# A change to a kernel

A Trainium2 kernel in raw Bass. Each change is traced through the code before it is run; then its result is given, and at the end why.

## The inputs

The reference program's inputs, by name, type and shape:

~~~text
L0_attn_hidden_states: float32 [32, 256, 128]
L0_attn_rel_pos: float32 [1]
L0_attn_Wq: float32 [128, 128]
L0_attn_Wk: float32 [128, 128]
L0_attn_Wv: float32 [128, 128]
L0_attn_Wo: float32 [128, 128]
L0_ffn_w_router: float32 [16, 128]
L0_ffn_gate_up_proj: float32 [16, 128, 512]
L0_ffn_down_proj: float32 [16, 256, 128]
L0_ffn_w_gate: float32 [256, 128]
L0_ffn_w_up: float32 [256, 128]
L0_ffn_w_down: float32 [128, 256]
L1_attn_Wq: float32 [128, 128]
L1_attn_bq: float32 [128]
L1_attn_Wk: float32 [128, 128]
L1_attn_bk: float32 [128]
L1_attn_Wv: float32 [128, 128]
L1_attn_bv: float32 [128]
L1_attn_Wo: float32 [128, 128]
L1_attn_bo: float32 [128]
L1_ffn_attention_mask: float32 [4, 1, 512, 512]
L1_ffn_position_ids: int32 [4, 512]
L1_ffn_router_w: float32 [128, 1]
L1_ffn_router_b: float32 [1]
L1_ffn_wq: float32 [128, 128]
L1_ffn_wk: float32 [128, 128]
L1_ffn_wv: float32 [128, 128]
L1_ffn_wo: float32 [128, 128]
L1_ffn_w1: float32 [128, 512]
L1_ffn_w2: float32 [512, 128]
L1_ffn_ln1: float32 [128]
L1_ffn_ln2: float32 [128]
~~~

## The kernel

This version passes the check below. Parts that the changes do not touch are left out, as marked.

~~~python
from contextlib import ExitStack
import numpy as np
import concourse.bass as bass
from concourse import mybir
F32 = mybir.dt.float32
BF16 = mybir.dt.bfloat16
I32 = mybir.dt.int32
U32 = mybir.dt.uint32
ALU = mybir.AluOpType
ACT = mybir.ActivationFunctionType
AX = mybir.AxisListType
P = 128
B, S, D = 32, 256, 128
TPS = S // P
NT = B * TPS
LN_EPS = 1e-5
RH, RD = 8, D // 8
RPAD = 32
RT = P // RPAD
PAR = RPAD // RD
NE = 16
# ... lines 22 to 24 left out
def after(engine, sem, count):
    if isinstance(count, int) and count <= 0:
        return
    engine.wait_ge(sem, count)
# ... lines 29 to 31 left out
def pipeline(engine, steps, n, first):
    def written(it):
        for step, lag in steps:
            if 0 <= it - lag < n:
                step(it - lag, (it - lag) % 2, (it - lag) // 2)
    for it in range(first):
        written(it)
    with engine.Fori(first // 2, n // 2) as k:
        for turn in range(2):
            for step, lag in steps:
                c = turn - lag
                step(k * 2 + c, c % 2, k + c // 2)
    for it in range(n, n + 1 + max(lag for _, lag in steps)):
        written(it)
FIRST = 8
X_PARTS = (1, 4, 8, B)
# ... lines 48 to 57 left out
    def sbuf(self, name, shape, dtype=F32):
        return self.ctx.enter_context(self.nc.sbuf_tensor(name, shape, dtype))
    def psum(self, name, shape, dtype=F32):
        return self.ctx.enter_context(self.nc.psum_tensor(name, shape, dtype))
    def sem(self, name):
        self.sems.append(self.nc.alloc_semaphore(name))
        return self.sems[-1]
def retention_phase(nc, w, keep):
    with Memory(nc) as m:
        x_sb, h2_all, h2T_all, logits_all = keep["x"], keep["h2"], keep["h2T"], keep["logits"]
        ident = keep["ident"]
# ... lines 69 to 71 left out
        wo = m.sbuf("r_wo", [P, D])
# ... lines 73 to 78 left out
        half = m.sbuf("r_half", [P, TPS])
        eps = m.sbuf("r_eps", [P, TPS])
        zeros = m.sbuf("r_zeros", [P, TPS])
# ... lines 82 to 93 left out
        hT = m.sbuf("r_hT", [P, 2, S])
        qT = m.sbuf("r_qT", [P, 2, PAR, S])
        kT = m.sbuf("r_kT", [P, 2, S])
        v_pad = m.sbuf("r_v_pad", [P, 2, TPS, RT, PAR * PAR, RD])
# ... lines 98 to 102 left out
        oT = m.sbuf("r_oT", [P, 2, S])
# ... lines 104 to 121 left out
        hT_copied = m.sem("r_hT_copied")
# ... lines 123 to 126 left out
        v_copied = m.sem("r_v_copied")
# ... lines 128 to 135 left out
        oT_copied = m.sem("r_oT_copied")
        y_done = m.sem("r_y_done")
# ... lines 138 to 156 left out
        v_own = lambda p, tiles: v_pad[:, p, tiles, :, 0:PAR * PAR:PAR * PAR - 1]
        block = m.ctx.enter_context(nc.Block())
        @block.sync
        def _(sp):
            for part, end in enumerate(X_PARTS):
                tiles = slice(TPS * X_PARTS[part - 1] if part else 0, TPS * end)
# ... lines 163 to 214 left out
        def _(dve):
# ... lines 216 to 240 left out
            def decay_scores(tile):
                def step(s, p, r):
                    if isinstance(s, int) and s == 0 and tile == 0:
                        dve.wait_ge(loaded_late, LOADED_LATE)
                    after(dve, score_sum, RT * s + tile + 1)
                    if tile == 0:
                        after(dve, oT_sum, s - 1)
                    own = decay[:, tile * PAR:(tile + 1) * PAR].unsqueeze(1).to_broadcast([P, TPS, PAR, P])
                    nc.vector.tensor_tensor(score[:, p, tile], ps_score[tile][:], own, ALU.mult).then_inc(score_done, 1)
                return step
            def residual(s, p, r):
                after(dve, y_done, s + 1)
                tiles = x_sb[:, bass.ds(s * TPS, TPS), :]
# ... lines 254 to 270 left out
        def _(act):
# ... lines 272 to 277 left out
            def norm(s, p, h, rstd, shift, done):
# ... lines 279 to 306 left out
            def copy_oT(s, p, r):
                after(act, oT_sum, s + 1)
                after(act, y_done, s - 1)
                nc.scalar.copy(oT[:, p], ps_turns[:, 1]).then_inc(oT_copied, 1)
            def copy_hT(s, p, r):
# ... lines 312 to 327 left out
        def _(pe):
# ... lines 329 to 347 left out
            def sum_state(s, p, r):
                after(pe, k_tok_done, s + 1)
                after(pe, v_copied, s + 1)
                nc.tensor.matmul(ps_kv[:, 3], k_tok[:, p], v_own(p, 0), start=True, stop=True).then_inc(state_sum, 1)
# ... lines 352 to 362 left out
            def sum_values(s, p, r):
# ... lines 364 to 368 left out
                nc.tensor.matmul(ps_turns[:, 1, P:], state[:, p], q_late[:, p], start=True, stop=False,
                                 skip_group_check=True)
# ... lines 371 to 379 left out
            def output(s, p, r):
# ... lines 381 to 386 left out
                ins.then_inc(y_done, 1)
# ... lines 388 to 416 left out
def pad_heads(wo, size):
    groups = D // size * RPAD // P
    padded = np.zeros((groups, P // RPAD, RPAD, D), wo.dtype)
# ... lines 420 to 431 left out
def mixture_phase(nc, w, keep):
    with Memory(nc) as m:
        x_sb, h2_all, h2T_all, logits = keep["x"], keep["h2"], keep["h2T"], keep["logits"]
        ident, w_up = keep["ident"], keep["expert_up"]
        sorted_in, sorted_out = keep["sorted_in"], keep["sorted_out"]
        before = m.sbuf("m_before", [P, P])
# ... lines 438 to 453 left out
        tiles = m.sbuf("m_tiles", [P, NE])
# ... lines 455 to 503 left out
            for to, name in ((before, "before"), (rank, "rank"), (tile_no, "tile_no"), (shared_up, "shared_up"),
                             (shared_down, "shared_down")):
# ... lines 506 to 542 left out
        def _(dve):
# ... lines 544 to 584 left out
            def scale(s, p, r):
                some = h2_all[:, bass.ds(s * TPS, TPS), :]
                nc.vector.tensor_tensor(some, some, score[:, bass.ds(s * TPS, TPS)].unsqueeze(2)
                                        .to_broadcast([P, TPS, D]), ALU.mult).then_inc(scaled, 1)
# ... lines 589 to 598 left out
            def gated(s, p, r):
                after(dve, gate_done, s + 1)
                after(dve, down_done, s - 1)
                nc.vector.tensor_tensor(hidden[:, p], gate[:, p], bank[2 + p].rearrange("p (f s) -> p f s", f=EB),
                                        ALU.mult).then_inc(hidden_done, 1)
            def add_shared(s, p, r):
                after(dve, down_done, s + 1)
                some = x_sb[:, bass.ds(s * TPS, TPS), :]
                nc.vector.tensor_tensor(some, some, bank[4 + p][:, 0:S].rearrange("p (t d) -> p t d", t=TPS),
                                        ALU.add).then_inc(shared_added, 1)
# ... lines 609 to 621 left out
        def _(act):
# ... lines 623 to 631 left out
            def copy_xeT(t, p, r):
                after(act, xeT_done, t + 1)
                after(act, up_e_done, t - 1)
                nc.scalar.copy(xeT[:, p], bank[6 + p][:, 0:PAIR * P].rearrange("p (j s) -> p j s", j=PAIR)).then_inc(xeT_copied, 1)
# ... lines 636 to 639 left out
            def copy_ye(t, p, r):
                after(act, ye_done, t + 1)
                after(act, stored[p], 16 * r)
                nc.scalar.copy(ye[:, p], bank[5][:, 0:PAIR * D].rearrange("p (j d) -> p j d", j=PAIR)).then_inc(ye_copied, 1)
            pipeline(act, [(copy_xeT, 2), (copy_ye, 6), (gate_of_e, 2)], NX // PAIR, 10)
        @block.tensor
        def _(pe):
# ... lines 647 to 683 left out
            def read_experts(use):
                def step(t, p, r):
                    _, experts[use] = nc.values_load_multi_w_load_instructions(
                        expert_i[0:1, bass.ds(t * PAIR, PAIR)], engines=[mybir.EngineType.PE], min_val=0, max_val=NE - 1)
# ... lines 688 to 719 left out
AH, AD = 16, D // 16
HALVES = 2
HH = AH // HALVES
PARTS = 3
PAIRS = PARTS * PARTS
QK_ROWS = PAIRS * AD
EXP_ROWS = QK_ROWS + PARTS
UNIT = 4
M_UNITS = AH // UNIT * TPS
# ... lines 729 to 734 stand in the diff
    SLOT_OF["me"[_i % 2], _i // 2] = 1 if _i == 2 * M_UNITS - 1 else _i % 3
def last_user(kind, slot, at):
    for back in range(1, 2 * M_UNITS + 1):
        i = at - back
        j = i % (2 * M_UNITS)
        if "me"[j % 2] == kind and SLOT_OF[kind, j // 2] == slot:
            return (0 if i >= 0 else 1), j // 2
    raise ValueError(slot)
def twice(half_factor, n):
    return n * half_factor * 2
def after_most(engine, sem, count, most):
    after(engine, sem, min(count, most) if isinstance(count, int) else count)
def attention_phase(nc, w, keep, out):
    with Memory(nc) as m:
        x_sb, given = keep["x"], keep["h2"]
        ident = keep["ident"]
        gathered = keep["gathered"]
        late = keep["late"]
        wq, wk, wv, wo = late["a_wq"], late["a_wk"], late["a_wv"], late["a_wo"]
        bq, bk, bv, bo, router = late["a_bq"], late["a_bk"], late["a_bv"], late["a_bo"], late["d_rw"]
        bq_scaled = m.sbuf("a_bq_scaled", [P, 1])
        ident_b = m.sbuf("a_ident_b", [P, P], BF16)
        zeros = m.sbuf("a_zeros", [P, 1])
# ... lines 758 to 767 left out
        hT = m.sbuf("a_hT", [P, 2, S])
        qk = m.sbuf("a_qk", [P, 2, 2, S])
        rest = m.sbuf("a_rest", [P, 2, S])
        part = m.sbuf("a_part", [P, 2, 2, PARTS, S], BF16)
        SLOTS = 2 * PARTS + PARTS - 1
        part_dram = nc.dram_tensor("part_dram", (2, HALVES, SLOTS, AD, HH, S), BF16, kind="Internal").ap()
# ... lines 774 to 789 stand in the diff
        minus_mean3 = m.sbuf("e_minus_mean", [P, TPS])
        rstd3 = m.sbuf("e_rstd", [P, 2, TPS])
        shift3 = m.sbuf("e_shift", [P, 2, TPS])
# ... lines 793 to 796 left out
        slots = [m.psum(f"a_slot{i}", [P, UNIT, S]) for i in range(3)]
        ps_o = m.psum("a_ps_o", [P, 2, S])
        ps_misc = m.psum("a_ps_misc", [P, 512])
        preset = m.sem("a_preset")
        preset_v = m.sem("a_preset_v")
# ... lines 802 to 811 left out
        hT_copied = m.sem("a_hT_copied")
        qk_done = m.sem("a_qk_done")
        qk_copied = m.sem("a_qk_copied")
        v_done = m.sem("a_v_done")
        v_copied = m.sem("a_v_copied")
        v_padded = m.sem("a_v_padded")
        bias_sum = m.sem("a_bias_sum")
# ... lines 819 to 825 left out
        maxT_copied = m.sem("a_maxT_copied")
        max_in = [[m.sem(f"a_max_in{i}{j}") for j in range(2)] for i in range(2)]
        e_filled = m.sem("a_e_filled")
# ... lines 829 to 839 stand in the diff
        stats3_done = m.sem("e_stats_done")
        ve3_done = m.sem("e_ve_done")
        rstd3_done = m.sem("e_rstd_done")
        shift3_done = m.sem("e_shift_done")
        h3_done = m.sem("e_h_done")
        product_done = m.sem("e_product_done")
        w_done = m.sem("e_w_done")
        out_done = m.sem("e_out_done")
# ... lines 848 to 853 stand in the diff
        @block.sync
        def _(sp):
            sp.wait_ge(preset, 4)
            for p in range(2):
                for half in range(HALVES):
                    sp.dma_start(k_stack[QK_ROWS:EXP_ROWS, p, half], ones_b[:]).then_inc(ones_in, 16)
            def store_parts(s, p, r):
# ... lines 861 to 870 left out
            def fill(half):
                def step(s, p, r):
                    after(sp, e_filled, ((s - 2) * 4 + 2 * half + 2) * (M_UNITS // 8) * 2)
                    after(sp, part_stored[p][half], twice(16, r + 1))
                    sp.dma_start(q_stack[0:QK_ROWS, p, half],
                                 part_dram[p, half, 0:PARTS].rearrange("a d h s -> (a d) (h s)").unsqueeze(1)
                                 .to_broadcast([PARTS * AD, PARTS, HH * S])).then_inc(filled[p][half], 16)
                    sp.dma_start(k_stack[0:QK_ROWS, p, half],
                                 bass.AP(part_dram.tensor, part_dram[p, half, PARTS].offset,
                                         [[HH * S, PARTS * AD], [AD * HH * S, PARTS], [1, HH * S]])
                                 ).then_inc(filled[p][half], 16)
                return step
            def give_max(half):
                def step(s, p, r):
# ... lines 885 to 890 stand in the diff
                sp.dma_start(by_token(keep["x_rows"], s), x_sb[:, bass.ds(s * TPS, TPS), :]).then_inc(x_stored[p], 16)
# ... lines 892 to 902 stand in the diff
                    sp.wait_ge(max_in[p][half], 16 * B // 2)
        @block.gpsimd
        def _(pool):
            nc.gpsimd.memset(half_pow[:], -0.5).then_inc(preset, 1)
            nc.gpsimd.memset(eps[:], LN_EPS).then_inc(preset, 1)
            nc.gpsimd.memset(zeros[:], 0.0).then_inc(preset, 1)
            nc.gpsimd.memset(ones_b[:], 1.0).then_inc(preset, 1)
            pool.wait_ge(preset, 4)
            pool.wait_ge(preset_v, 3)
            def add_given(s, p, r):
                if isinstance(s, int) and s < ROUNDS:
                    for n, tiles in enumerate(GATHERS):
                        if s * TPS <= tiles[-1] and (tiles[0] < (s + 1) * TPS or s == ROUNDS - 1):
                            pool.wait_ge(gathered[n], 16 * len(tiles))
                some = x_sb[:, bass.ds(s * TPS, TPS), :]
                nc.gpsimd.tensor_tensor(some, some, given[:, bass.ds(s * TPS, TPS), :], ALU.add).then_inc(added, 1)
# ... lines 919 to 923 left out
            def inv_std_of(s, p, stats_done, mv, ve, minus_mean, ve_done, rstd, rstd_done, shift, shift_done, used):
                after(pool, stats_done, s + 1)
                after(pool, rstd_done, s)
                nc.gpsimd.tensor_tensor(ve[:], mv[:, p, :, 1], eps[:], ALU.add).then_inc(ve_done, 1)
# ... lines 928 to 934 left out
                nc.gpsimd.tensor_tensor(shift[:, p], minus_mean[:], rstd[:, p], ALU.mult).then_inc(shift_done, 1)
# ... lines 936 to 940 left out
            def split(steps, at, value, left, high, mid, low, shape):
# ... lines 942 to 953 left out
            def split_max(half):
                def step(s, p, r):
                    after(pool, m_read, M_UNITS * s + (half + 1) * M_UNITS // 2)
                    after(pool, maxT_done, HALVES * (s - 1) + half + 1)
                    split(max_step, 8 * s + 4 * half, neg_max[:, p, half], max_rest[:], max_part[:, half, :, 0],
                          max_part[:, half, :, 1], max_part[:, half, :, 2], [P, TPS, HH])
                return step
# ... lines 961 to 969 stand in the diff
                after(pool, w_done, s - 1)
                nc.gpsimd.tensor_tensor(product[:, p], h3[:, p], router[:].unsqueeze(1).to_broadcast([P, TPS, D]),
                                        ALU.mult).then_inc(product_done, 1)
                after(pool, out_stored[p], 16 * r)
                nc.gpsimd.tensor_tensor(x_plus_h[:, p], x_sb[:, bass.ds(s * TPS, TPS), :], h3[:, p], ALU.add
# ... lines 975 to 978 left out
            pipeline(pool, [(gather_more, 0), (split_max(1), 4), (add_given, 0), (split_qk, 2), (bias, 2), (inv_std3, 7),
                           (pad_v, 3), (split_max(0), 3), (inv_std, 0), (weigh, 7)], B, ROUNDS)
        @block.vector
# ... lines 982 to 988 stand in the diff
            nc.vector.tensor_scalar(bq_scaled[:], bq[:], SCALE, None, ALU.mult).then_inc(preset_v, 1)
            def given_added(s, p, r):
                after(dve, added, s + 1)
            def stats_of(s, p, r):
                for t in range(TPS):
                    nc.vector.bn_stats(stats[:, p, t], x_sb[:, s * TPS + t, :]).then_inc(stats_part, 1)
            def settle(s, p, r):
                after(dve, stats_part, TPS * (s + 1))
            def moments(s, p, r):
# ... lines 998 to 1000 left out
            def maximum(j):
                half, t, g = j // 4, j % 4 // 2, j % 2
                def step(s, p, r):
                    after(dve, m_filled, M_UNITS * s + j + 1)
                    if j % 4 == 0:
                        after(dve, max_step, 8 * (s - 2) + 4 * half + 4)
# ... lines 1007 to 1024 stand in the diff
                some = x_sb[:, bass.ds(s * TPS, TPS), :]
                nc.vector.tensor_tensor(some, some, ps_misc[:, 0:S].rearrange("p (t d) -> p t d", t=TPS), ALU.add
                                        ).then_inc(y_added, 1)
            def y_is_added(s, p, r):
                after(dve, y_added, s + 1)
            def stats3_of(s, p, r):
# ... lines 1031 to 1036 stand in the diff
                    ins = nc.vector.bn_aggr(mv3[:, p, t], stats3[:, p, t])
                ins.then_inc(stats3_done, 1)
# ... lines 1039 to 1048 stand in the diff
            nc.scalar.preload_act_table(ACT.Exp)
            def copy_hT(s, p, r):
                after(act, hT_done, s + 1)
                after(act, v_done, s - 1)
                nc.scalar.copy(hT[:, p], ps_misc[:, 0:S]).then_inc(hT_copied, 1)
            def copy_v(s, p, r):
                after(act, v_done, s + 1)
                after(act, v_padded, s - 1)
                nc.scalar.copy(v_tok[:, p], ps_misc[:, 0:S].rearrange("p (t d) -> p t d", t=TPS)).then_inc(v_copied, 1)
            def norm(s, p, r):
# ... lines 1059 to 1064 left out
            def copy_qk(s, p, r):
# ... lines 1066 to 1068 left out
                nc.scalar.activation(qk[:, p, 1], ps_misc[:, S:], ACT.Identity, bias=bk[:]).then_inc(qk_copied, 1)
            def copy_maxT(half):
                def step(s, p, r):
                    after(act, maxT_done, HALVES * s + half + 1)
                    after(act, max_in[1 - p][half], 16 * (r + p))
                    nc.scalar.copy(max_T[:, half], ps_misc[:].bitcast(BF16)[0:PARTS * HH, 0:S]).then_inc(maxT_copied, 1)
                return step
            def exponential(j):
                def step(s, p, r):
                    after(act, e_filled, M_UNITS * s + j + 1)
# ... lines 1079 to 1094 stand in the diff
                for t in range(TPS):
                    ins = nc.scalar.activation(h3[:, p, t], x_sb[:, s * TPS + t, :], ACT.Identity,
# ... lines 1097 to 1108 stand in the diff
                slot, at = SLOT_OF[kind, j], 2 * j + (kind == "e")
                s_m, s_e = (s, s - 1) if kind == "m" else (s + 1, s)
                back, unit = last_user("m", slot, at)
                after_most(pe, m_read, M_UNITS * (s_m - back) + unit + 1, ALL_M)
                back, unit = last_user("e", slot, at)
                after_most(pe, e_read, M_UNITS * (s_e - back) + unit + 1, ALL_E)
            def for_maximum(j):
                half, t, g = j // 4, j % 4 // 2, j % 2
                def step(s, p, r):
                    if j % 4 == 0:
                        after(pe, filled[p][half], 16 * FILLS * (r + 1))
                    free_slot("m", j, s)
                    for q in range(UNIT):
                        head = g * UNIT + q
                        ins = nc.tensor.matmul(slots[SLOT_OF["m", j]][:, q],
                                               q_stack[0:QK_ROWS, p, half, head, t * P:(t + 1) * P],
                                               k_stack[0:QK_ROWS, p, half, head], start=True, stop=True)
                    ins.then_inc(m_filled, 1)
                return step
            def for_exponential(j):
                half, g, t = j // 4, j % 4 // 2, j % 2
                def step(s, p, r):
                    if j % 4 == 0:
                        after(pe, max_in[p][half], 16 * (r + 1))
                    free_slot("e", j, s)
                    for q in range(UNIT):
                        head = g * UNIT + q
                        ins = nc.tensor.matmul(slots[SLOT_OF["e", j]][:, q],
                                               k_stack[0:EXP_ROWS, p, half, head, t * P:(t + 1) * P],
                                               q_stack[0:EXP_ROWS, p, half, head], start=True, stop=True)
                    ins.then_inc(e_filled, 1)
                return step
            def values(g):
# ... lines 1142 to 1161 stand in the diff
                for n, (_, other_lag, read, per, which) in enumerate(TURNS):
                    if isinstance(s, int) or n == (at - 1) % len(TURNS):
                        other = s + lag - other_lag - (1 if n >= at else 0)
                        if isinstance(s, int):
                            if other < 0:
                                continue
                            other = min(other, B - 1)
                        after(pe, read, per * other + which + 1)
            def transpose_h(s, p, r):
                after(pe, h_done, s + 1)
                misc_free("hT", s)
                for t in range(TPS):
                    ins = nc.tensor.transpose(ps_misc[:, t * P:(t + 1) * P], h[:, p, t], ident[:])
                ins.then_inc(hT_done, 1)
            def transpose_max(half):
                def step(s, p, r):
                    after(pe, max_step, 8 * s + 4 * half + 4)
                    misc_free(f"max{half}", s)
                    for t in range(TPS):
                        ins = nc.tensor.transpose(ps_misc[:].bitcast(BF16)[0:PARTS * HH, t * P:(t + 1) * P],
# ... lines 1182 to 1197 stand in the diff
                nc.tensor.matmul(ps_misc[:, 0:S], wq[:], hT[:, p], start=True, stop=True)
                nc.tensor.matmul(ps_misc[:, S:], wk[:], hT[:, p], start=True, stop=True).then_inc(qk_done, 1)
            def project_v(s, p, r):
                misc_free("v", s)
                for t in range(TPS):
# ... lines 1203 to 1230 stand in the diff
HG = 4
# ... lines 1232 to 1238 stand in the diff
IDS = 4
RMS_EPS = 1e-6
TWO_PI = 2 * np.pi
C1 = 6.28125
C2 = float(np.float32(np.round((TWO_PI - C1) * 2.0 ** 21) / 2.0 ** 21))
C3 = float(TWO_PI - C1 - C2)
ROUND = 1.5 * 2.0 ** 23
def routed_phase(nc, w, keep, out):
    with Memory(nc) as m:
        work, w_tok = keep["h2"], keep["w_tok"]
        ident = keep["ident"]
# ... lines 1250 to 1290 left out
        qk = m.sbuf("d_qk", [P, G, 2 * AH, AD])
        swapped = m.sbuf("d_swapped", [P, G, 2 * AH, AD])
        v_pad = m.sbuf("d_v_pad", [P, G, AH, APAD])
# ... lines 1294 to 1299 left out
        oT = m.sbuf("d_oT", [P, 2, AG, P])
# ... lines 1301 to 1324 left out
        v_copied = m.sem("d_v_copied")
# ... lines 1326 to 1339 left out
        oT_done = m.sem("d_oT_done")
        oT_copied = m.sem("d_oT_copied")
        y_done = m.sem("d_y_done")
# ... lines 1343 to 1355 left out
        def normalise(engine, half):
            some = prob[:, halves[half], :, 0:K]
            return engine.tensor_tensor(some, some, total[:, halves[half]].unsqueeze(3).to_broadcast([P, HG, AH, K]),
                                        ALU.mult)
# ... lines 1360 to 1363 left out
        def spread_k(engine, wait, g, done):
            wait.wait_ge(qkT_copied, g + 1)
            after(wait, score_done, g - SPREADS + 1)
            engine.tensor_tensor(k_spread[:, g % SPREADS],
                                 kT[:, g].rearrange("p (b j) -> p b j", b=GB).unsqueeze(2).to_broadcast([P, GB, AH, SEL]),
                                 t["d_own_head"][:].unsqueeze(1).unsqueeze(3).to_broadcast([P, GB, AH, SEL]),
                                 ALU.mult).then_inc(done, 1)
# ... lines 1371 to 1376 left out
        def _(pool):
            nc.gpsimd.memset(half_pow[:], -0.5).then_inc(preset, 1)
            nc.gpsimd.memset(ones[:], 1.0).then_inc(preset, 1)
            nc.gpsimd.memset(v_pad[:], 0.0).then_inc(preset, 1)
# ... lines 1381 to 1400 left out
            normalise(nc.gpsimd, 1).then_inc(normed, 1)
# ... lines 1402 to 1406 left out
        def _(dve):
# ... lines 1408 to 1424 left out
            v.tensor_tensor(spread_i[:], top_i[:].unsqueeze(1).to_broadcast([B, B, SEL]),
                            ident[0:B, 0:B].unsqueeze(2).to_broadcast([B, B, SEL]), ALU.mult).then_inc(top_done, 1)
# ... lines 1427 to 1445 left out
            v.tensor_scalar(ms[:], mv_sel[:, :, 1], LN_EPS, None, ALU.add).then_inc(ms_done, 1)
# ... lines 1447 to 1451 left out
            def mean_square(x):
                chained(v.tensor_tensor(square[:], x[:], x[:], ALU.mult))
                chained(v.tensor_reduce(ms[:], square[:], AX.X, ALU.add))
                v.tensor_scalar(ms[:], ms[:], 1.0 / D, RMS_EPS, ALU.mult, ALU.add).then_inc(ms_done, 1)
            by_token = lambda a: a[:].unsqueeze(2).to_broadcast([P, G, D])
            mean_square(h_sel)
            dve.wait_ge(rstd_done, 2)
            v.tensor_tensor(xn[:], h_sel[:], by_token(rstd), ALU.mult).then_inc(xn_done, 1)
# ... lines 1460 to 1477 left out
            for half in range(2):
                gs = slice(half * HG, (half + 1) * HG)
                dve.wait_ge(qkv_done, (half + 1) * HG)
                dve.wait_ge(v_copied, (half + 1) * HG)
# ... lines 1482 to 1490 left out
                v.tensor_tensor(qk[:, gs], qk[:, gs], swapped[:, gs], ALU.add).then_inc(roped, 1)
# ... lines 1492 to 1503 left out
            for half, gs in enumerate(halves):
# ... lines 1505 to 1509 left out
                else:
                    v.reciprocal(total[:, gs], total[:, gs]).then_inc(total_done, 1)
# ... lines 1512 to 1521 left out
            dve.wait_ge(y_done, G)
            x1 = xn
            v.tensor_tensor(x1[:], h_sel[:], ps[:, :, 0:D], ALU.add).then_inc(x1_done, 1)
# ... lines 1525 to 1529 left out
            v.tensor_tensor(square[:], x1[:], by_token(rstd), ALU.mult).then_inc(xn_done, 1)
            for gs in halves:
# ... lines 1532 to 1534 left out
                v.tensor_tensor(square[:, gs], xn[:, gs], x_sel[:, gs], ALU.add).then_inc(result_done, 1)
        @block.scalar
        def _(act):
# ... lines 1538 to 1541 left out
            for g in range(G):
                act.wait_ge(qkv_done, g + 1)
                nc.scalar.copy(v_pad[:, g, :, 0:AD], ps[:, g, 2 * D:3 * D].rearrange("p (h e) -> p h e", h=AH)
                               ).then_inc(v_copied, 1)
# ... lines 1546 to 1550 left out
            for g in range(G):
                act.wait_ge(qkT_done, g + 1)
                nc.scalar.mul(qT[:, g], ps[:, g, 0:P], AD ** -0.5)
                nc.scalar.copy(kT[:, g], ps[:, g, P:2 * P]).then_inc(qkT_copied, 1)
            for g in range(G):
                act.wait_ge(maskT_done, g + 1)
                nc.scalar.copy(mask_T[:, g].rearrange("p c i -> p (c i)"), ps[:, g, 0:S]).then_inc(maskT_copied, 1)
            for g in range(G):
                act.wait_ge(mask_done, g + 1)
                nc.scalar.copy(mask[:, g], ps[:, g, 0:SEL]).then_inc(mask_read, 1)
# ... lines 1561 to 1564 left out
            for g in range(G):
                act.wait_ge(oT_done, g + 1)
                after(act, y_done, g - 1)
                nc.scalar.copy(oT[:, g % 2].rearrange("p a i -> p (a i)"), ps[:, g]).then_inc(oT_copied, 1)
# ... lines 1569 to 1577 left out
        def _(pe):
# ... lines 1579 to 1595 left out
            def transpose_xn(n, xn):
                pe.wait_ge(xn_done, n + 1)
                for g in range(G):
                    nc.tensor.transpose(ps[:, g, 0:P], xn[:, g], ident[:]).then_inc(xnT_done, 1)
# ... lines 1600 to 1631 left out
            def transpose_and_output(g):
                pe.wait_ge(oT_copied, g + 1)
                for a in range(AG):
                    ins = nc.tensor.matmul(ps[:, g, 0:D], oT[:, g % 2, a], t["d_wo"][:, a], start=a == 0, stop=a == AG - 1)
                ins.then_inc(y_done, 1)
            for g in range(G):
# ... lines 1638 to 1642 left out
                ins.then_inc(oT_done, 1)
# ... lines 1644 to 1671 left out
        internal = lambda name, rows: nc.dram_tensor(name, (rows, D), F32, kind="Internal").ap()
# ... lines 1673 to 1683 left out
def layouts(inputs):
    a0 = {k[8:]: v for k, v in inputs.items() if k.startswith("L0_attn_")}
    f0 = {k[7:]: v for k, v in inputs.items() if k.startswith("L0_ffn_")}
    a1 = {k[8:]: v for k, v in inputs.items() if k.startswith("L1_attn_")}
    f1 = {k[7:]: v for k, v in inputs.items() if k.startswith("L1_ffn_")}
    on_all = lambda v: np.broadcast_to(v[None], (P,) + v.shape)
    w = {**constants(), **constants2(), **constants4(),
         "x": a0["hidden_states"].reshape(NT, P, D).transpose(1, 0, 2),
         "r_wq": a0["Wq"], "r_wk": a0["Wk"], "r_wv": a0["Wv"], "r_wo": a0["Wo"],
         "router": f0["w_router"].T, "eu": f0["gate_up_proj"].transpose(1, 0, 2),
# ... lines 1694 to 1702 stand in the diff
         "d_ln1": f1["ln1"][:, None], "d_ln2": f1["ln2"][:, None],
         "d_position": f1["position_ids"][:, :S].reshape(IDS * S, 1),
         "d_mask": f1["attention_mask"][:, 0, :S, :S].reshape(IDS * S, S)}
    return {name: np.ascontiguousarray(a) for name, a in w.items()}
# ... lines 1707 to 1718 left out
~~~

## The check

Each version is built for the chip and then run in the instruction-level simulator with its race detector on. The run must end, and the outputs must be finite and agree with the reference within bounds. A version can fail by a data race, a semaphore race, a deadlock, NaN or inf, wrong values, a read of memory that it has not written, or a refusal by the build. The simulator fills memory that was never written with NaN and refuses most reads of bytes that still belong to an earlier tile.

## Change 1, to the kernel above

~~~diff
--- before.py
+++ after.py
@@ -729,6 +729,8 @@
 PT_RING = 4
 APAD = 32
 AG = AH // 4
+SHARE = 2
+APART = APAD // SHARE
 ROUNDS = 14
 SLOT_OF = {}
 for _i in range(2 * M_UNITS):
@@ -774,16 +776,18 @@
         q_stack = m.sbuf("a_q_stack", [P, 2, HALVES, HH, S], BF16)
         k_stack = m.sbuf("a_k_stack", [P, 2, HALVES, HH, S], BF16)
         v_tok = m.sbuf("a_v_tok", [P, 2, TPS, D])
-        v_pad = m.sbuf("a_v_pad", [P, 2, TPS, AH, APAD])
+        v_pad = m.sbuf("a_v_pad", [P, 2, TPS, AH // SHARE, SHARE * SHARE, APART])
         neg_max = m.sbuf("a_neg_max", [P, 2, HALVES, TPS, HH])
         max_rest = m.sbuf("a_max_rest", [P, TPS, HH])
         max_part = m.sbuf("a_max_part", [P, HALVES, TPS, PARTS, HH], BF16)
         max_T = m.sbuf("a_max_T", [PARTS * HH, HALVES, S], BF16)
         pT = m.sbuf("a_pT", [P, PT_RING, UNIT, S])
-        oT_pad = m.sbuf("a_oT_pad", [P, AG, S])
-        inv_sum = m.sbuf("a_inv_sum", [P, TPS, AH])
-        o_tok = m.sbuf("a_o_tok", [P, 2, TPS, AH, AD])
-        oT = m.sbuf("a_oT", [P, 2, S])
+        o_sums = m.sbuf("a_o_sums", [P, 2, HALVES, S])
+        SUMS = HALVES * S // APART
+        o_inv = m.sbuf("a_o_inv", [P, 2, SUMS])
+        inv_dram = nc.dram_tensor("inv_dram", (2, P // APART, HALVES * S), F32, kind="Internal").ap()
+        o_scale = m.sbuf("a_o_scale", [P, 2, HALVES, S])
+        oT = m.sbuf("a_oT", [P, 2, HALVES, S])
         stats3 = m.sbuf("e_stats", [P, 2, TPS, 6])
         mv3 = m.sbuf("e_mv", [P, 2, TPS, 2])
         ve3 = m.sbuf("e_ve", [P, TPS])
@@ -829,11 +833,11 @@
         e_read = m.sem("a_e_read")
         o_done = m.sem("a_o_done")
         o_copied = m.sem("a_o_copied")
-        otok_done = m.sem("a_otok_done")
+        sums_in = [m.sem(f"a_sums_in{i}") for i in range(2)]
         inv_done = m.sem("a_inv_done")
-        otok_copied = m.sem("a_otok_copied")
+        inv_stored = [m.sem(f"a_inv_stored{i}") for i in range(2)]
+        scale_in = [m.sem(f"a_scale_in{i}") for i in range(2)]
         oT_done = m.sem("a_oT_done")
-        oT_copied = m.sem("a_oT_copied")
         y_done = m.sem("a_y_done")
         y_added = m.sem("a_y_added")
         stats3_part = m.sem("e_stats_part")
@@ -848,6 +852,7 @@
         x_stored = [m.sem(f"e_x_stored{i}") for i in range(2)]
         out_stored = [m.sem(f"e_out_stored{i}") for i in range(2)]
         FILLS = 2
+        v_own = lambda tiles: tiles[:, :, 0:SHARE * SHARE:SHARE * SHARE - 1]
         ALL_M, ALL_E = M_UNITS * B, M_UNITS * B
         SCALE = AD ** -0.5
         block = m.ctx.enter_context(nc.Block())
@@ -885,6 +890,19 @@
                     after(sp, maxT_copied, HALVES * s + half + 1)
                     sp.dma_start(q_stack[QK_ROWS:EXP_ROWS, p, half], max_T[:, half]).then_inc(max_in[p][half], 16)
                 return step
+            def collect_sums(s, p, r):
+                after(sp, o_copied, s + 1)
+                size = 2 * HALVES * S
+                sp.dma_start(o_inv[:, p], bass.AP(o_sums[:].tensor, o_sums[AD:, p].offset,
+                                                  [[size * APART, P // APART], [SUMS, APART], [1, SUMS]])
+                             ).then_inc(sums_in[p], 16)
+            def store_inv(s, p, r):
+                after(sp, inv_done, s + 1)
+                sp.dma_start(inv_dram[p].rearrange("k (i n) -> (k i) n", n=SUMS), o_inv[:, p]).then_inc(inv_stored[p], 16)
+            def spread_inv(s, p, r):
+                after(sp, inv_stored[p], twice(8, r + 1))
+                sp.dma_start(o_scale[:, p], inv_dram[p].unsqueeze(1).to_broadcast([P // APART, APART, HALVES * S])
+                             ).then_inc(scale_in[p], 16)
             by_token = lambda rows, s: rows[bass.ds(s * S, S), :].rearrange("(t p) d -> p t d", p=P)
             def store_x(s, p, r):
                 after(sp, y_added, s + 1)
@@ -892,11 +910,12 @@
             def store_out(s, p, r):
                 after(sp, out_done, s + 1)
                 sp.dma_start(by_token(out, s), x_plus_h[:, p]).then_inc(out_stored[p], 16)
-            pipeline(sp, [(fill(1), 3), (store_x, 8), (give_max(1), 4), (store_parts, 2),
-                           (fill(0), 2), (give_max(0), 3), (store_out, 8)], B, ROUNDS)
+            pipeline(sp, [(fill(1), 3), (store_x, 8), (spread_inv, 6), (give_max(1), 4), (collect_sums, 5), (store_parts, 2),
+                           (fill(0), 2), (give_max(0), 3), (store_inv, 5), (store_out, 8)], B, ROUNDS)
             for p in range(2):
                 sp.wait_ge(x_stored[p], 16 * B // 2)
                 sp.wait_ge(out_stored[p], 16 * B // 2)
+                sp.wait_ge(scale_in[p], 16 * B // 2)
             for p in range(2):
                 for half in range(HALVES):
                     sp.wait_ge(filled[p][half], 16 * FILLS * B // 2)
@@ -961,9 +980,9 @@
             def pad_v(s, p, r):
                 after(pool, v_copied, s + 1)
                 after(pool, o_done, AG * (s - 1))
-                nc.gpsimd.tensor_tensor(v_pad[:, p, :, :, 0:AD].rearrange("p t h e -> p (t h) e"),
-                                        v_tok[:, p].rearrange("p t (h e) -> p (t h) e", h=AH),
-                                        zeros[:].unsqueeze(1).to_broadcast([P, TPS * AH, AD]), ALU.add
+                nc.gpsimd.tensor_tensor(v_own(v_pad[:, p].rearrange("p t j a e -> p (t j) a e"))[..., 0:AD],
+                                        v_tok[:, p].rearrange("p t (j a e) -> p (t j) a e", a=SHARE, e=AD),
+                                        zeros[:].unsqueeze(1).unsqueeze(1).to_broadcast([P, TPS * AH // SHARE, SHARE, AD]), ALU.add
                                         ).then_inc(v_padded, 1)
             def weigh(s, p, r):
                 after(pool, h3_done, s + 1)
@@ -982,7 +1001,8 @@
         def _(dve):
             nc.vector.memset(v_pad[:], 0.0).then_inc(preset_v, 1)
             dve.wait_ge(preset_v, 1)
-            nc.vector.memset(v_pad[:, :, :, :, AD:AD + 1], 1.0).then_inc(preset_v, 1)
+            nc.vector.memset(v_own(v_pad[:].rearrange("p u t j a e -> p (u t j) a e"))[..., AD:AD + 1], 1.0
+                             ).then_inc(preset_v, 1)
             dve.wait_ge(bias_sum, 1)
             nc.vector.tensor_tensor(bo[:], bo[:], ps_misc[:, 0:D], ALU.add)
             nc.vector.tensor_copy(ident_b[:], ident[:])
@@ -1007,18 +1027,13 @@
                     nc.vector.tensor_reduce(neg_max[:, p, half, t, g * UNIT:(g + 1) * UNIT], slots[SLOT_OF["m", j]][:],
                                             AX.X, ALU.max, negate=True).then_inc(m_read, 1)
                 return step
-            def normalise(t):
-                def step(s, p, r):
-                    after(dve, otok_done, TPS * s + t + 1)
-                    o = ps_misc[:].rearrange("p (h e) -> p h e", h=AH)
-                    nc.vector.reciprocal(inv_sum[:, t], o[:, :, AD]).then_inc(inv_done, 1)
-                    after(dve, inv_done, TPS * s + t + 1)
-                    if t == 0:
-                        after(dve, oT_done, s - 1)
-                    nc.vector.tensor_tensor(o_tok[:, p, t], o[:, :, 0:AD],
-                                            inv_sum[:, t].unsqueeze(2).to_broadcast([P, AH, AD]), ALU.mult
-                                            ).then_inc(otok_copied, 1)
-                return step
+            def normalise(s, p, r):
+                after(dve, scale_in[p], 16 * (r + 1))
+                after(dve, y_done, s - 1)
+                nc.vector.tensor_tensor(oT[:, p], o_sums[:, p], o_scale[:, p], ALU.mult).then_inc(oT_done, 1)
+            def invert(s, p, r):
+                after(dve, sums_in[p], 16 * (r + 1))
+                nc.vector.reciprocal(o_inv[:, p], o_inv[:, p]).then_inc(inv_done, 1)
             def add_y(s, p, r):
                 after(dve, biased, s + 1)
                 after(dve, y_done, s + 1)
@@ -1031,6 +1046,7 @@
                 for t in range(TPS):
                     nc.vector.bn_stats(stats3[:, p, t], x_sb[:, s * TPS + t, :]).then_inc(stats3_part, 1)
             def settle3(s, p, r):
+                after(dve, ve3_done, 2 * (s - 1))
                 after(dve, stats3_part, TPS * (s + 1))
             def moments3(s, p, r):
                 for t in range(TPS):
@@ -1039,10 +1055,10 @@
             def add_up(s, p, r):
                 after(dve, product_done, s + 1)
                 nc.vector.tensor_reduce(w_tok[:, bass.ds(s * TPS, TPS)], product[:, p], AX.X, ALU.add).then_inc(w_done, 1)
-            pipeline(dve, [(maximum(0), 3), (add_y, 6), (given_added, 0), (maximum(1), 3), (y_is_added, 6),
-                           (stats_of, 0), (maximum(2), 3), (settle, 0), (normalise(0), 5), (stats3_of, 6), (settle3, 6),
-                           (maximum(3), 3), (moments3, 6), (moments, 0), (maximum(4), 3), (normalise(1), 5),
-                           (maximum(5), 3), (add_up, 8), (maximum(6), 3), (maximum(7), 3)], B, ROUNDS)
+            pipeline(dve, [(maximum(0), 3), (given_added, 0), (maximum(1), 3),
+                           (stats_of, 0), (maximum(2), 3), (normalise, 6), (settle, 0), (maximum(3), 3), (moments, 0),
+                           (maximum(4), 3), (add_y, 6), (y_is_added, 6), (maximum(5), 3), (stats3_of, 6), (settle3, 6),
+                           (maximum(6), 3), (moments3, 6), (invert, 5), (maximum(7), 3), (add_up, 8)], B, ROUNDS)
         @block.scalar
         def _(act):
             act.wait_ge(preset_v, 3)
@@ -1079,16 +1095,10 @@
                     after(act, o_done, AG * s + j // 2 - 1)
                     nc.scalar.activation(pT[:, j % PT_RING], slots[SLOT_OF["e", j]][:], ACT.Exp).then_inc(e_read, 1)
                 return step
-            def copy_o(half):
-                def step(s, p, r):
-                    after(act, o_done, AG * s + 2 * half + 2)
-                    after(act, otok_done, TPS * s)
-                    nc.scalar.copy(oT_pad[:, 2 * half:2 * half + 2], ps_o[:]).then_inc(o_copied, 1)
-                return step
-            def copy_oT(s, p, r):
-                after(act, oT_done, s + 1)
-                after(act, y_done, s - 1)
-                nc.scalar.copy(oT[:, p], ps_misc[:, 0:S]).then_inc(oT_copied, 1)
+            def copy_o(s, p, r):
+                after(act, o_done, AG * (s + 1))
+                after(act, oT_done, s - 1)
+                nc.scalar.copy(o_sums[:, p], ps_o[:]).then_inc(o_copied, 1)
             def norm3(s, p, r):
                 after(act, shift3_done, s + 1)
                 after(act, out_done, s - 1)
@@ -1097,12 +1107,14 @@
                                                bias=shift3[:, p, t:t + 1], scale=rstd3[:, p, t:t + 1])
                 ins.then_inc(h3_done, 1)
             e = [(exponential(j), 4) for j in range(M_UNITS)]
-            pipeline(act, [e[0], e[1], (copy_maxT(1), 4), (copy_o(1), 5), (copy_hT, 1), e[2], e[3], (copy_qk, 1),
-                           (norm3, 7), e[4], e[5], (copy_maxT(0), 3), (copy_o(0), 4), e[6], (copy_v, 1), (norm, 0),
-                           e[7], (copy_oT, 5)], B, ROUNDS)
+            pipeline(act, [e[0], e[1], (copy_maxT(1), 4), (copy_o, 5), (copy_hT, 1), e[2], e[3], (copy_qk, 1),
+                           (norm3, 7), e[4], e[5], (copy_maxT(0), 3), e[6], (copy_v, 1), (norm, 0),
+                           e[7]], B, ROUNDS)
         @block.tensor
         def _(pe):
-            nc.tensor.matmul(ps_misc[:, 0:D], bv[:], wo[:], start=True, stop=True).then_inc(bias_sum, 1)
+            for half in range(HALVES):
+                ins = nc.tensor.matmul(ps_misc[:, 0:D], bv[:, half], wo[:, half], start=half == 0, stop=half == HALVES - 1)
+            ins.then_inc(bias_sum, 1)
             pe.wait_ge(preset_v, 3)
             pe.wait_ge(ones_in, 16 * 2 * HALVES)
             def free_slot(kind, j, s):
@@ -1142,20 +1154,19 @@
                 def step(s, p, r):
                     if g == 0:
                         after(pe, v_padded, s + 1)
-                    if g % 2 == 0:
-                        after(pe, o_copied, HALVES * s + g // 2)
+                        after(pe, o_copied, s)
                     after(pe, e_read, M_UNITS * s + 2 * g + 2)
                     for t in range(TPS):
                         for q in range(UNIT):
-                            ins = nc.tensor.matmul(ps_o[q * APAD:(q + 1) * APAD, g % 2], v_pad[:, p, t, g * UNIT + q],
-                                                   pT[:, (2 * g + t) % PT_RING, q], start=t == 0, stop=t == TPS - 1,
-                                                   skip_group_check=True)
+                            half, turn = g // SHARE, g % SHARE
+                            ins = nc.tensor.matmul(ps_o[q * APAD:(q + 1) * APAD, half],
+                                                   v_pad[:, p, t, half * UNIT + q, turn * SHARE:(turn + 1) * SHARE],
+                                                   pT[:, (2 * g + t) % PT_RING, q], start=t == 0 and turn == 0,
+                                                   stop=t == TPS - 1 and turn == SHARE - 1, skip_group_check=True)
                     ins.then_inc(o_done, 1)
                 return step
-            TURNS = (("y", 6, y_added, 1, 0), ("max1", 4, maxT_copied, 2, 1), ("hT", 1, hT_copied, 1, 0),
-                     ("token0", 5, otok_copied, 2, 0), ("qk", 1, qk_copied, 1, 0),
-                     ("token1", 5, otok_copied, 2, 1), ("max0", 3, maxT_copied, 2, 0), ("v", 1, v_copied, 1, 0),
-                     ("oT", 5, oT_copied, 1, 0))
+            TURNS = (("max1", 4, maxT_copied, 2, 1), ("hT", 1, hT_copied, 1, 0), ("qk", 1, qk_copied, 1, 0),
+                     ("y", 6, y_added, 1, 0), ("max0", 3, maxT_copied, 2, 0), ("v", 1, v_copied, 1, 0))
             def misc_free(name, s):
                 at = [turn[0] for turn in TURNS].index(name)
                 lag = TURNS[at][1]
@@ -1182,16 +1193,6 @@
                                                   max_part[:, half, t].rearrange("p a h -> p (a h)"), ident_b[:])
                     ins.then_inc(maxT_done, 1)
                 return step
-            def by_token(t):
-                def step(s, p, r):
-                    if t == 0:
-                        after(pe, o_copied, HALVES * (s + 1))
-                    misc_free(f"token{t}", s)
-                    for g in range(AG):
-                        ins = nc.tensor.transpose(ps_misc[:, g * P:(g + 1) * P], oT_pad[:, g, t * P:(t + 1) * P],
-                                                  ident[:])
-                    ins.then_inc(otok_done, 1)
-                return step
             def project_qk(s, p, r):
                 after(pe, hT_copied, s + 1)
                 misc_free("qk", s)
@@ -1203,28 +1204,27 @@
                     ins = nc.tensor.matmul(ps_misc[:, t * D:(t + 1) * D], hT[:, p, t * P:(t + 1) * P], wv[:],
                                            start=True, stop=True)
                 ins.then_inc(v_done, 1)
-            def transpose_o(s, p, r):
-                after(pe, otok_copied, TPS * (s + 1))
-                misc_free("oT", s)
-                for t in range(TPS):
-                    ins = nc.tensor.transpose(ps_misc[:, t * P:(t + 1) * P],
-                                              o_tok[:, p, t].rearrange("p h e -> p (h e)"), ident[:])
-                ins.then_inc(oT_done, 1)
             def output(s, p, r):
-                after(pe, oT_copied, s + 1)
+                after(pe, oT_done, s + 1)
                 misc_free("y", s)
                 for t in range(TPS):
-                    ins = nc.tensor.matmul(ps_misc[:, t * D:(t + 1) * D], oT[:, p, t * P:(t + 1) * P], wo[:],
-                                           start=True, stop=True)
+                    for half in range(HALVES):
+                        ins = nc.tensor.matmul(ps_misc[:, t * D:(t + 1) * D], oT[:, p, half, t * P:(t + 1) * P],
+                                               wo[:, half], start=half == 0, stop=half == HALVES - 1)
                 ins.then_inc(y_done, 1)
             M = [(for_maximum(j), 3) for j in range(M_UNITS)]
             E = [(for_exponential(j), 4) for j in range(M_UNITS)]
-            pipeline(pe, [M[0], (output, 6), E[0], M[1], E[1], (transpose_max(1), 4), (values(3), 5), M[2],
-                           (transpose_h, 1), E[2], (by_token(0), 5), M[3], E[3], (project_qk, 1), (values(0), 4), M[4],
-                           E[4], (by_token(1), 5), M[5], E[5], (values(1), 4), (transpose_max(0), 3), M[6], E[6],
-                           (project_v, 1), M[7], E[7], (transpose_o, 5), (values(2), 4)], B, ROUNDS)
+            pipeline(pe, [M[0], E[0], M[1], E[1], (transpose_max(1), 4), (values(3), 5), M[2], (transpose_h, 1), E[2],
+                           M[3], E[3], (project_qk, 1), (values(0), 4), M[4], E[4], (output, 6), M[5], E[5],
+                           (values(1), 4), (transpose_max(0), 3), M[6], E[6], (project_v, 1), M[7], E[7],
+                           (values(2), 4)], B, ROUNDS)
 def by_half(weight):
-    return np.ascontiguousarray(weight.reshape(-1, HALVES, HH, AD).transpose(0, 1, 3, 2).reshape(-1, D))
+    split = weight.reshape(-1, HALVES, UNIT, SHARE, AD)
+    return np.ascontiguousarray(split.transpose(0, 1, 4, 3, 2).reshape(-1, D))
+def by_share(weight):
+    padded = np.zeros((UNIT, SHARE, SHARE, AD, HALVES, D), weight.dtype)
+    padded[:, :, 0] = weight.reshape(HALVES, UNIT, SHARE, AD, D).transpose(1, 2, 3, 0, 4)
+    return padded.reshape(P, HALVES, D)
 SEL = S // 8
 GB = P // SEL
 G = B // GB
@@ -1232,7 +1232,7 @@
 SPREADS = 4
 FF = 512
 FB = FF // P
-LATE = {"a_wq": [P, D], "a_wk": [P, D], "a_wv": [P, D], "a_wo": [P, D], "a_bq": [P, 1], "a_bk": [P, 1], "a_bv": [P, D],
+LATE = {"a_wq": [P, D], "a_wk": [P, D], "a_wv": [P, D], "a_wo": [P, HALVES, D], "a_bq": [P, 1], "a_bk": [P, 1], "a_bv": [P, HALVES, D],
         "a_bo": [P, D], "d_rw": [P, D], "d_rb": [P, 1], "d_wqkv": [P, 3 * D], "d_wo": [P, AG, D],
         "d_ln1": [P, 1], "d_ln2": [P, 1], "d_own_head": [P, AH], "d_pick": [B, GB, G],
         "d_row": [P, G], "d_row_ids": [P, G], "d_real": [P, 1], "d_inv": [P, AD // 2], "d_column": [P, TPS]}
@@ -1694,9 +1694,9 @@
          "ed": f0["down_proj"].reshape(NE, EB, P, D).transpose(2, 0, 1, 3),
          "shared_up": np.stack([f0["w_gate"].T, f0["w_up"].T], 1).reshape(P, 2, EB, P),
          "shared_down": f0["w_down"].T.reshape(EB, P, D).transpose(1, 0, 2),
-         "a_wq": by_half(a1["Wq"].T), "a_wk": by_half(a1["Wk"].T), "a_wv": a1["Wv"].T, "a_wo": a1["Wo"].T,
+         "a_wq": by_half(a1["Wq"].T), "a_wk": by_half(a1["Wk"].T), "a_wv": a1["Wv"].T, "a_wo": by_share(a1["Wo"].T),
          "a_bq": by_half(a1["bq"][None]).T, "a_bk": by_half(a1["bk"][None]).T,
-         "a_bv": on_all(a1["bv"]).T, "a_bo": on_all(a1["bo"]),
+         "a_bv": by_share(on_all(a1["bv"]).T), "a_bo": on_all(a1["bo"]),
          "d_rw": on_all(f1["router_w"][:, 0]), "d_rb": on_all(f1["router_b"]),
          "d_wqkv": np.concatenate([f1["wq"], f1["wk"], f1["wv"]], 1), "d_wo": pad_heads(f1["wo"], AD),
          "d_w1": f1["w1"], "d_w2": f1["w2"].reshape(FB, P, D).transpose(1, 0, 2),
~~~

### Trace

1. Hunks in order.
   - Constants SHARE=2, APART=16.
   - `v_pad` becomes [P,2,TPS,8,4,16]. `oT_pad`, `inv_sum` and `o_tok` go. `o_sums`, `o_inv`, DRAM `inv_dram` and `o_scale` come. `oT` gains a half axis.
   - Semaphores `otok_*` and `oT_copied` go; `sums_in`, `inv_stored` and `scale_in` come.
   - `v_own` added.
   - SP gains `collect_sums`, `store_inv`, `spread_inv`, a new order and end waits.
   - Pool `pad_v` and the DVE memset use the new layout.
   - DVE: one `normalise`, plus `invert`; `settle3` gains a wait; new order.
   - ACT: one `copy_o`; `copy_oT` goes.
   - PE: bias sum over halves, `values`, `TURNS`, `output`, new order, two transposes gone.
   - Host: `by_half`, `by_share`, LATE shapes.

2. Do heads agree? `by_half` orders a half's columns (AD, SHARE, UNIT), so stack head h = share*4+unit is true head half*8+unit*2+share. `for_exponential` j gives half=j//4 and head g*4+q, hence share g, unit q. `values(g)` has half=g//2, turn=g%2, and reads `v_pad[:, p, t, half * UNIT + q, turn*2:turn*2+2]`. `pad_v` puts true head 2j+a at j, in block 0 (a=0) or 3 (a=1) through the step of 3. Turn 0 takes blocks 0,1 (head, zeros); turn 1 takes 2,3 (zeros, head). Output row q*32+share*16+e matches `by_share`, whose row is unit*32+share*16+sub*8+e with sub 0 filled. `bv` is 128 by 128 after `.T` and pads the same way. Heads agree.

3. PSUM accumulation. `ps_o` is 2*256*4 = 2048 bytes, one bank for both halves. Could `start` at g=2 destroy half 0? The Trainium skill's PSUM page says the start flag clears bits, not data, over the bank and the written quadrants. Half 0 has had g=0 and g=1, t=0 and 1, before g=2 is issued, and each q is its own quadrant. PE order is values(3) of s, then values(0) of s+1, never two open halves in one quadrant. All 32 rows of each quadrant are written, zeros included, so the full copy reads nothing unwritten. In `output`, t=0 closes before t=1 starts. Both survive.

4. `v_pad` initialisation. The whole tile is zeroed, `preset_v` 1 is awaited, then ones go to element 8 of blocks 0 and 3: [P,32,2,1]. `pad_v` writes [P,16,2,8] from [P,16,2,8]; the zeros broadcast is [P,16,2,8]. Three increments still feed `wait_ge(preset_v, 3)`.

5. Does `collect_sums` address the sums? The row of `o_sums` is 2*2*256 = 1024 = `size`. The start is partition AD=8, and dim 0 steps 16 rows, 8 times: 8,24,...,120. Sums stand at q*32+share*16+8, the same set. Later dims [32,16],[1,32] cover 512 elements in that row, so no later dim steps a partition. The destination is [128,32], 4096 elements on both sides. `store_inv` sees [8,512] as [128,32]; partition k*16+i returns to row k, offset 32i. `spread_inv` repeats row k on 16 partitions. Every new DMA destination names each element once.

6. WAR on the two-deep buffers, middle trip s=20, p=0. `copy_o` waits `oT_done` 19, so normalise(18) is complete, and that waited `scale_in[0]` 16*10. Behind it stand spread(18), store(18), invert(18) and collect(18). Hence `o_sums[0]`, `o_inv[0]`, `inv_dram[0]` and `o_scale[0]` are all idle before `copy_o`(20), and every writer of 20 follows it. `oT[0]`: `after(dve, y_done, s - 1)`=19 covers output(18). For s=0 and 1 these counts are not positive and the slots are fresh.

7. Semaphores. `twice(8, r + 1)` is 16(r+1), one whole DMA. Can two DMAs share `sums_in[p]` in flight? By step 6 collect(20) issues only after collect(18) has been consumed; the same holds for the other two pairs. The final SP wait is 16*16=256 for 16 DMAs per parity.

8. `ps_misc` order. PE issues max1, hT, qk, y, max0, v, exactly `TURNS`. For max1 the predecessor is n=5: other = s+4-1-1 = s+2, the previous turn's v. For y, other = s+6-1 = s+5, the same turn's qk. For max0, other = s+3-6 = s-3, y of the same turn, through `y_added`. Each write waits for the reader of the previous occupant, so the bank sees no PE write against a DVE or ACT read. The last trips clamp to B-1=31, and those readers still run in their own tails.

9. Deadlock, turn k.
   - PE: values(3) of k-5 needs `e_read` 8(k-4), from ACT turn k-1. ACT `copy_o` of k-5 needs it before e[2]; PE has only M0,E0,M1,E1,max1 ahead of it, none of which needs this turn's e[0] or e[1]. values(0) of k-4 needs `o_copied` k-4, that copy.
   - SP `collect_sums` follows `give_max(1)`, which needs ACT's copy_maxT(1), placed before copy_o. `store_inv` follows `give_max(0)`, which needs max0 on PE after `output`. `output` needs normalise of k-6, whose store was turn k-1 and whose spread is early in SP turn k. DVE invert, late in turn k, needs only collect of turn k.
   - `fill(0)` waits for E[3] of turn k; PE reaches it without that fill, since M[0] uses the previous turn's.
   - max0 needs y_added, which DVE does after maximum(4); M[4] precedes `output`. Slots: M5 reuses E3's, E5 reuses M4's, read just before `add_y`.
   No cycle forms. Prologue and tail use the same order.

10. Pool. `pad_v` of k-3 waits `o_done` 4(k-4), values(3) of k-5 in turn k, which does not need that pad. split_max(0) follows and waits maximum(3), after normalise; neither needs that pool step.

11. `settle3` waits `ve3_done` 2*(s-1). One increment per item is printed; lines 928 to 934 are left out, and the `minus_mean` write needed there fits a second. The wait before `moments3` protects `mv3[p]`. At turn k it wants items through k-8, which pool finishes in turn k-1. The hidden count decides whether it is 2; the printed lines give no contradiction.

12. `add_y` still waits `biased` and `y_done`; `y_is_added` still precedes `stats3_of`. All waits that left with the removed copies guarded removed buffers. `exponential` keeps its ring wait: unit j needs g=j//2-2 consumed, count 4s+j//2-1.

13. Space: new 12544 bytes against 8320 per partition, plus 1024 in LATE; the total cannot be formed. Operands: lhsT is [P,2,16], M=32; all DVE inputs start at partition 0; reciprocal takes only sums, which are positive.

14. Weighing: the riskiest new access is `copy_o` overwriting `o_sums[p]` while the DMA chain of s-2 might run; `after(act, oT_done, s - 1)` closes it. The residue is the unseen `ve3_done` count and total space. The forecast is a pass.

Verdict before the run: it passes the check (chance of passing: 80 in 100).

### Result

The version passed the check. It also gave the right result on a Trainium2 chip.

## Why change 1 passed

A near version failed with a data race:

~~~text
RaceCondition: Single-core race (core 0)
WRITE(e_mv) without proper synchronization with prior op READ(e_mv) which is Pool instruction #1440, but this WRITE is only synchronized with Pool instructions through #1439.
Prior Instruction I-6089 :  PL TensorTensor wait:S[e_rstd_done]>=29 out=[dt.float32@e_ve_set:[[2, 128], [1, 2]]] in=[dt.float32@e_mv_set+5:[[8, 128], [2, 2]], dt.float32@a_eps_set:[[2, 128], [1, 2]]] op=AluOpType.add  update:S[e_ve_done]++1
Current Instruction I-6930 : DVE BNStatsAggregate wait:S[e_stats_part]>=64 out=[dt.float32@e_mv_set+4:[[8, 128], [1, 2]]] in=[dt.float32@e_stats_set+12:[[24, 128], [1, 6]]] 
~~~

From that version to this one:

~~~diff
--- before.py
+++ after.py
@@ -1047,4 +1047,5 @@
                     nc.vector.bn_stats(stats3[:, p, t], x_sb[:, s * TPS + t, :]).then_inc(stats3_part, 1)
             def settle3(s, p, r):
+                after(dve, ve3_done, 2 * (s - 1))
                 after(dve, stats3_part, TPS * (s + 1))
             def moments3(s, p, r):
~~~

The easiest break was `mv3`. `moments3` of item s writes the half that Pool's `nc.gpsimd.tensor_tensor(ve[:], mv[:, p, :, 1], eps[:], ALU.add)` read for item s-2.

No printed line guarded this directly. In the starting kernel a chain did: `add_y` waited for `output`, `output` for `copy_oT`, and ACT issued `copy_oT` last in its turn. That was after `norm3` of item s-2, which waits `shift3_done`. The change removes `copy_oT`, and `output` now waits for DVE's `oT_done`.

Other waits on PE still reach back to ACT in ordinary turns: y's turn in `TURNS` waits `qk_copied`, for instance. In the tail that count is clamped to item 31, and the exponentials end at turn 35. At turn 37, item 31, these paths no longer cover `norm3` of item 29.

The message fits exactly. The Pool reader waits `e_rstd_done` >= 29 and reads `e_mv_set+5`: item 29, half 1. The DVE writer waits `e_stats_part` >= 64 = 2*32 and writes `e_mv_set+4`: item 31, half 1.

`after(dve, ve3_done, 2 * (s - 1))`, the only differing line, asks for 60 at item 31, so the reads through item 29 are finished. The rule, an ordered reuse of the half, comes from the message.

The trace in hindsight. The forecast was right. Step 11 decided it: it tied the `settle3` wait to `mv3[p]` and to items through k-8.

Step 12 is false: "All waits that left with the removed copies guarded removed buffers." The `oT_copied` wait in `output` also ordered the reuse of `mv3`, through `copy_oT` and the earlier `norm3`. The near version shows the race once that chain is gone.

Step 14 ranked `copy_o` as riskiest and left the new `settle3` wait as a residue.

Step 11 rested on left-out lines for two `ve3_done` increments per item. The result settles that: one per item gives 32 in all, and a wait for 60 would hang. The pass also settles the space total that step 13 could not form.

To carry over. When a change removes a copy between engines, check which other double buffers its waits ordered indirectly. Follow the last trips of the pipeline, where clamped counts and finished steps stop ordering what the middle trips order.
